# A change to a kernel

A Trainium2 kernel in raw Bass for eight cores. Each change is traced through the code before it is run; then its result is given, and at the end why.

## The kernel

This version passes the check below. Parts that the changes do not touch are left out, as marked.

~~~python
import concourse.bass as bass
from concourse import mybir
from contextlib import ExitStack
import numpy as np
F32 = mybir.dt.float32
BF16 = mybir.dt.bfloat16
ALU = mybir.AluOpType
ACT = mybir.ActivationFunctionType
AXX = mybir.AxisListType.X
B, L, D = 8, 512, 128
H, DK, CH = 4, 32, 32
NCH = L // CH
FIR_S, FIR_L = 5, 64
NS = 16
NT = L // 128
TAPS = 5
NF = L // 2 + 3
NC = NF + 4
NE, HE = 8, 64
PAD = 4
# ... lines 21 to 26 stand in the diff
    p = np.arange(128)
# ... lines 28 to 81 left out
for _name, _v in shape_tables().items():
    TAT[_name] = (_n, _v.shape[1])
    _n += _v.shape[1]
# ... lines 85 to 98 stand in the diff
        n[0] += 1
        ins.then_inc(sem, 1)
        eng.wait_ge(sem, n[0])
    return link
class Mem:
    def __init__(self, nc, ctx):
        sb = lambda n, s, d=F32: ctx.enter_context(nc.sbuf_tensor(n, s, d))
        self.w = sb("weights", [128, WCOLS])
        self.t = sb("tables", [128, TCOLS])
# ... lines 108 to 112 left out
        self.small = sb("small", [128, 128])
# ... lines 114 to 117 left out
        self.xd = sb("x_experts", [128, L])
        self.hd = sb("h_experts", [128, L])
        self.work = sb("work", [128, 76, L])
        self.rows = nc.dram_tensor("scan_rows", (4, 128, 2 * L), F32)
        self.dft = self.work[:, DWORK:DWORK + 5, :].rearrange("p a n -> p (a n)")[:, 0:2 * NT * NF].rearrange("p (a t n) -> p a t n", a=2, t=NT)
        self.fw = self.work[:, DWORK + 5:DWORK + 25, :].rearrange("p (t k) n -> p t k n", t=TAPS)
# ... lines 124 to 131 stand in the diff
    def W(self, name):
        a, n = WAT[name]
        return self.w[:, a:a + n]
    def T(self, name):
        a, n = TAT[name]
        return self.t[:, a:a + n]
    def s(self, i):
        return self.work[:, i, :]
# ... lines 140 to 143 left out
    def __init__(self, m, h):
        self.m, self.h_no, self.L, self.NT = m, h, L // 2, NT // 2
        self.cols = slice(self.L * h, self.L * h + self.L)
        self.ones, self.small, self.sel, self.W, self.T = m.ones, m.small, m.sel, m.W, m.T
        self.xd, self.hd = m.xd[:, self.cols], m.hd[:, self.cols]
        self.ps = [m.ps[4 * h + i % 4][:, 0:self.L] for i in range(8)]
    def s(self, i):
        return self.m.work[:, i, self.cols]
# ... lines 152 to 157 left out
        _, i, p = due.pop(due.index(min(due, key=lambda x: x[:2])))
# ... lines 159 to 161 left out
class Stream:
    def __init__(self, *stages, pace=1.0):
        self.stages, self.pace = stages, pace
        self.engines = [e for e in COMPUTE if any(e in progs for _, (_, progs) in stages)]
    def program(self, engine, eng, sems, met):
        for i, (start, (_, progs)) in enumerate(self.stages):
            if i and engine in self.engines:
# ... lines 169 to 188 stand in the diff
    yield 0
    if loaded:
        pe.wait_ge(m.loads["x"], 16)
# ... lines 192 to 233 left out
    prep, sm = prep_of(m), m.small
    AT = 45
    def vector(v, S):
        yield AT
        link = linker(v, S["chain"])
# ... lines 239 to 264 left out
    def scalar(a, S):
        yield AT + 1
        a.wait_ge(S["sp_in"], 1)
        nc.scalar.activation(sm[:, 90:91], sm[:, 89:90], ACT.Exp).then_inc(S["exps"], 1)
        nc.scalar.activation(sm[:, 93:97], m.W("res"), ACT.Exp, scale=-1.0).then_inc(S["exps"], 1)
        nc.scalar.activation(sm[:, 97:98], m.W("sw"), ACT.Exp, scale=-1.0).then_inc(S["exps"], 1)
        nc.scalar.activation(sm[:, 23:87], m.W("Alog"), ACT.Exp).then_inc(S["exps"], 1)
        a.wait_ge(S["exps"], 4)
        nc.scalar.activation(sm[:, 91:92], sm[:, 90:91], ACT.Ln, bias=sm[:, 122:123]).then_inc(S["exps"], 2)
        a.wait_ge(S["projected"], 1)
        nc.scalar.activation(m.inp_basis[:, :], m.ps[7][:, 0:256], ACT.Copy)
        yield AT + 60
        a.wait_ge(S["decay_rows"], 1)
        nc.scalar.activation(m.a_rep[:, :], m.ps[5][:, 0:64], ACT.Copy)
# ... lines 279 to 288 left out
        rates = sm[:, 23:87].rearrange("p (a g r) -> p a g r", a=4, r=4)
        for b in range(4):
            for r in range(4):
                last = nc.tensor.matmul(m.ps[5][32 * r:32 * r + 32, 16 * b:16 * b + 16], m.T("ident")[:, 32 * b:32 * b + 32], rates[:, :, :, r], start=True, stop=True)
        last.then_inc(S["decay_rows"], 1)
    def gpsimd(g, S):
        yield 0
        g.wait_ge(m.loads["tables"], 16)
        nc.gpsimd.tensor_copy(m.sel[:, 0:8, :].rearrange("p q (r c) -> p (q r) c", c=32), m.T("ident_st").unsqueeze(2).to_broadcast([128, 32, 32]))
        nc.gpsimd.tensor_copy(m.sel[:, 8:16, :].rearrange("p n (e c) -> p (n e) c", e=2), m.T("ident")[:, 0:16].unsqueeze(2).to_broadcast([128, 16, 64]))
# ... lines 299 to 303 left out
AU = 10
# ... lines 305 to 310 stand in the diff
def st_over_chunks(mask):
    return mask.unsqueeze(1).to_broadcast([128, NCH, 32])
def l0_inputs(nc, m, d):
# ... lines 314 to 356 left out
    def vector(v, S):
        yield 0
        link = linker(v, S["chain"])
# ... lines 360 to 387 left out
        nc.vector.transpose(m.s(KT), m.s(KN))
# ... lines 389 to 395 stand in the diff
    GRP = NCH // 2
    gcol = lambda g: slice(256 * g, 256 * g + 256)
# ... lines 398 to 408 left out
    halves = lambda bank: m.ps[bank][:, :].rearrange("p (a t) -> p a t", a=2)
    QK = m.work[:, QN:KB + 1:KB - QN, :]
    R = m.work[:, KBT:KBT + 2, :]
    XR = m.work[:, XR_ST:XR_ST + 2, :]
# ... lines 413 to 419 stand in the diff
        multiplied = [0]
# ... lines 421 to 427 stand in the diff
            if multiplied[0] == PE_TAPS:
# ... lines 429 to 497 left out
    def vector(v, S):
        yield 0
        link = linker(v, S["link"])
# ... lines 501 to 519 left out
            link(nc.vector.tensor_tensor(ch(m.s(XST)[:, gc]), ch(m.s(ZST)[:, gc]), gmask("ident_st"), ALU.add))
# ... lines 521 to 528 left out
                nc.vector.tensor_tensor(ch(m.s(ZST)[:, gc]), ch(m.s(WST)[:, gc]), gmask("ident_st"), ALU.add).then_inc(S["z_plus"], 1)
# ... lines 530 to 552 left out
            nc.vector.scalar_tensor_tensor(ch(m.s(XTST)[:, gc]), ch(m.s(XST)[:, gc]), -1.0, gmask("ident_st"), ALU.mult, ALU.add).then_inc(S["pt"], 1)
# ... lines 554 to 570 left out
        nc.vector.tensor_tensor(m.s(FL), m.s(FL), m.ps[FIR_PS][:, :], ALU.add).then_inc(S["fir_sum"], 1)
# ... lines 572 to 578 stand in the diff
            a.wait_ge(S["nat"], g + 1)
            nc.scalar.activation(m.s(ATT_ST)[:, gcol(g)], halves(GRAM_PS[g])[:, 0, :], ACT.Copy).then_inc(S["att_sb"], 1)
# ... lines 581 to 589 left out
        for g in range(2):
            a.wait_ge(S["pt"], g + 1)
            n0, n1 = GRP * g, min(GRP * g + GRP, NCH - 1)
            nc.scalar.activation(m.s(ST_ALL)[:, 32 * n0 + 32:32 * n1 + 32], halves(KWU_PS[g])[:, 1, 0:32 * (n1 - n0)], ACT.Copy).then_inc(S["ku_sb"], 1)
        for g in range(2):
            a.wait_ge(S["g_st"], g + 1)
# ... lines 596 to 605 stand in the diff
def l0_gate(nc, m):
    vs = m.work[:, VS:VS + 2, :].rearrange("p a n -> p (a n)")[:, 64:64 + L]
    streams = (m.s(SHORT), m.s(FL), m.s(DELTA), vs)
# ... lines 609 to 645 left out
            last = nc.tensor.transpose(m.ps[1][0:16, 128 * t:128 * t + 128], pr[:, 16 * t:16 * t + 16], m.T("ident"))
# ... lines 647 to 657 left out
    def scalar(a, S):
# ... lines 659 to 686 left out
        nc.scalar.activation(m.s(T2), m.s(T2), ACT.Exp, scale=-0.5).then_inc(S["o_rstd"], 1)
    def vector(v, S):
# ... lines 689 to 694 stand in the diff
        nc.vector.tensor_tensor(m.s(ST)[32:48, :], m.ps[2][0:16, :], m.s(M2)[0:16, :], ALU.subtract).then_inc(S["stats"], 1)
# ... lines 696 to 730 left out
    def tensor(pe, S):
        yield 0
        yield from ln_tensor(nc, pe, S, m, m.x[:, :], (0, 1, 2), (0, 1))
        pe.wait_ge(S["h_ready"], 1)
        for i in range(2):
            nc.tensor.matmul(m.ps[2 + i][:, :], m.mixw[:, 2 * i, :], m.h, start=True, stop=False)
            nc.tensor.matmul(m.ps[2 + i][:, :], m.mixw[:, 2 * i + 1, :], m.hp[:, PAD - 1:PAD - 1 + L], start=False, stop=True).then_inc(S["rk"], 1)
        yield 16
        pe.wait_ge(S["k_act"], 1)
        nc.tensor.matmul(m.ps[4][:, :], m.W("Wvf"), m.s(K2), start=True, stop=True).then_inc(S["kv"], 1)
    def scalar(a, S):
        yield 0
        yield from ln_scalar(nc, a, S, m, (0, 1, 2), (0, 1))
        yield 11
        a.wait_ge(S["rk"], 1)
        nc.scalar.activation(m.s(R), m.ps[2][:, :], ACT.Tanh, scale=0.5).then_inc(S["r"], 1)
        a.wait_ge(S["rk"], 2)
        nc.scalar.activation(m.s(K), m.ps[3][:, :], ACT.Relu).then_inc(S["relu"], 1)
    def vector(v, S):
        yield 0
        yield from ln_vector(nc, v, S, m, m.x[:, :], m.h, (0, 1, 2), (0, 1))
        yield 15
        v.wait_ge(S["relu"], 1)
        nc.vector.tensor_tensor(m.s(K2), m.s(K), m.s(K), ALU.mult).then_inc(S["k_act"], 1)
        yield 17
        v.wait_ge(S["kv"], 1)
        v.wait_ge(S["r"], 1)
        nc.vector.scalar_tensor_tensor(m.s(R), m.s(R), 1.0, m.ps[4][:, :], ALU.add, ALU.mult).then_inc(S["rv"], 1)
        v.wait_ge(S["rv"], 1)
        nc.vector.scalar_tensor_tensor(m.x[:, :], m.s(R), 0.5, m.x[:, :], ALU.mult, ALU.add)
    return "ffn", {"tensor": tensor, "vector": vector, "scalar": scalar}
C_PC = 3
C_X1, C_ZS, C_ROWS = 4, 8, 10
C_XT, C_XP, C_T = 18, 20, 23
C_ACC = 33
C_CREP, C_H, C_DBU, C_HC = 0, (4, 5, 31), (22, 75), 23
C_XC = (18, 19, 20, 21)
C_YQ, C_U = 35, 35
YW = NC + 4
# ... lines 770 to 777 stand in the diff
    xt = m.work[:, C_XT:C_XT + 2, :].rearrange("p a n -> p (a n)")
    pc = m.work[:, C_PC, :].bitcast(BF16).rearrange("p (e n) -> p e n", e=2)
    i4 = [(e, k) for e in range(2) for k in range(2)]
    yq, xt4 = channel_spectra(m), xt.rearrange("p (t c) -> p t c", t=NT)
    SPLIT, SKIP = ((28, 29), (27, 30)), 0
    def near(r):
        y = yq[:, 2 * r:2 * r + 2, :]
        return [(m.combos[:, q, 2 * r:2 * r + 2, :], y[:, :, 2 + off:2 + off + NC], y[:, :, 2 - off:2 - off + NC], op)
                for q, (off, op) in enumerate([(o, op) for op in (ALU.add, ALU.subtract) for o in (1, 2)])]
# ... lines 787 to 794 left out
    def tensor(pe, S):
# ... lines 796 to 827 left out
        for i, (e, k) in enumerate(i4):
# ... lines 829 to 834 stand in the diff
        for k in range(2):
# ... lines 836 to 857 left out
        for pair in ((0, 1), (2, 3)):
# ... lines 859 to 867 left out
    def vector(v, S):
        yield 0
        link = linker(v, S["chain"])
# ... lines 871 to 886 left out
        link(nc.vector.memset(yq[:, 2:4, YW - 2:YW], 0.0))
        v.wait_ge(S["spectra"], 4)
# ... lines 889 to 895 stand in the diff
        yield 34
# ... lines 897 to 900 left out
        for i in range(4):
            yield 39 + i
            if i == 2:
                v.wait_ge(S["xd"], 2)
                split(nc.vector, link, 1)
# ... lines 906 to 917 stand in the diff
        nc.gpsimd.memset(yq[:, 0:2, 0:2], 0.0)
        link(nc.gpsimd.memset(yq[:, 0:2, YW - 2:YW], 0.0))
        g.wait_ge(S["spectra"], 2)
# ... lines 921 to 927 stand in the diff
            g.wait_ge(S["skip"], 2 * k + 2)
# ... lines 929 to 941 stand in the diff
# ... lines 942 to 945 left out
# ... lines 946 to 952 stand in the diff
    h_of, dbu_of = (lambda i: hs[i % len(hs)]), (lambda i: dbus[i % len(dbus)])
    da_of = lambda i: m.ps[DA_PS[i % 2]]
    units = ([("conv", o, part) for o in range(4) for part in ("odd", "even")]
             + [("chan", t, 0) for t in range(NT)] + [("time", j, part) for j in range(4) for part in ("odd", "even")])
    CONV, CHAN, TIME = 0, 8, 12
    width = {"conv": NC, "chan": L, "time": HALF}
    bank = lambda i: m.ps[UNIT_PS[i % 2]]
# ... lines 960 to 970 stand in the diff
        odd = b == "odd"
# ... lines 972 to 997 stand in the diff
            spent += cost(x)
            if closes(x):
# ... lines 1000 to 1022 stand in the diff
            _, e, ng, _ = tile_of(GROUP * g)
            if g >= 2:
                pe.wait_ge(S["dbu"], GROUP * (g - 1))
            nc.tensor.matmul(m.ps[B_PS[g % 2]][:, :], m.sel[0:96, ng, :], pc[0:96, e, :], start=True, stop=True).then_inc(S["b_rows"], 1)
        def c_rows(g):
            _, e, ng, _ = tile_of(GROUP * g)
# ... lines 1029 to 1041 stand in the diff
            g = i // GROUP
# ... lines 1043 to 1045 left out
            for unit, first, end in plan[i]:
# ... lines 1047 to 1049 left out
                for j in range(first, end):
# ... lines 1051 to 1059 stand in the diff
        def c_copy(g):
            a.wait_ge(S["c_rows"], g + 1)
            if g >= 2:
                a.wait_ge(S["hc"], GROUP * (g - 1))
            nc.scalar.activation(m.s(C_CREP + g % 2), m.ps[C_PS][:, :], ACT.Copy).then_inc(S["c_sb"], 1)
# ... lines 1065 to 1071 stand in the diff
                out = m.s(C_TH[p % 2])[:, 0:w]
# ... lines 1073 to 1081 left out
        def finish(i):
            kind, p, _ = units[i]
            th = m.s(C_TH[p % 2])
            if kind == "conv":
                a.wait_ge(S["combined"], p + 1)
                nc.scalar.activation(th, xc(p), ACT.Tanh, bias=m.small[:, 104 + p:105 + p], scale=0.5).then_inc(S["tanh"], 1)
                a.wait_ge(S["tanh"], p + 1)
                nc.scalar.activation(xc(p), xc(p), ACT.Identity, bias=m.W("fftb")[:, p:p + 1]).then_inc(S["gated"], 1)
# ... lines 1090 to 1096 stand in the diff
                if i >= 2:
# ... lines 1098 to 1106 left out
            for unit in ends[i - LEAVE] if i >= LEAVE else []:
# ... lines 1108 to 1117 stand in the diff
            if ng == 0:
                v.wait_ge(*loaded(i))
# ... lines 1120 to 1123 left out
        for i in range(TILE_COUNT):
            if i + 1 < TILE_COUNT:
                dbu(i + 1)
            _, e, _, _ = tile_of(i)
            v.wait_ge(S["dbu"], i + 1)
            v.wait_ge(S["da"], i + 1)
            if i >= len(hs):
# ... lines 1131 to 1141 stand in the diff
        def combine(unit):
            kind, p, _ = units[unit]
            odd, out = m.s(C_TH[p % 2]), xc(p)
# ... lines 1145 to 1150 left out
            nc.gpsimd.tensor_tensor(out[:, 0:HALF], out[:, 0:HALF], odd[:, 0:HALF], plus).then_inc(S["combined"], 1)
        def finish(unit):
# ... lines 1153 to 1160 stand in the diff
                    g.wait_ge(S["summed"], i - 7)
                nc.gpsimd.tensor_tensor(hc(i), h_of(i), m.s(C_CREP + i // GROUP % 2), ALU.mult).then_inc(S["hc"], 1)
            for unit in evens(i - LEAVE, ("conv", "time")):
# ... lines 1164 to 1215 stand in the diff
TILES = 4
# ... lines 1217 to 1219 left out
def l1_route(nc, m):
    NT, L = m.NT, m.L
    tok = m.s(SG)
    lg, mx, eq, m2, pk = tok[:, 0:8 * NT], tok[:, 32:32 + NT], tok[:, 40:40 + 8 * NT], tok[:, 36:36 + NT], tok[:, 128:128 + 32 * NT]
    picked, total = tok[:, 76:76 + NT], tok[:, 80:80 + NT]
# ... lines 1225 to 1243 left out
            last = nc.tensor.transpose(m.ps[6][0:32, 128 * t:128 * t + 128], pk[:, 32 * t:32 * t + 32], m.T("ident"))
# ... lines 1245 to 1275 left out
        link = linker(v, S["chain"])
# ... lines 1277 to 1306 left out
    col = {"a": 0, "b": 1, "g": 2}
    place = {"a": SA, "g": SG}
    bank = lambda i: m.ps[i % TILES]
    HALT_TILE = 5
    outs = [[(w, s) for w in kinds for s in range(3)] for kinds in ("bg", "bag")]
    before = (0, len(outs[0]))
# ... lines 1313 to 1375 left out
        link = linker(v, S["chain"])
        bias = lambda s: m.W("s2b")[:, 1:2] if s == 0 else m.small[:, 125:126]
# ... lines 1378 to 1429 left out
def l1_refine(nc, m, out_dram):
    H0, RES, OUT = HID, HM, HM + 1
    def tensor(pe, S):
        yield 0
        for k in range(2):
            nc.tensor.matmul(m.ps[5 + k][:, :], m.W("r1")[:, 128 * k:128 * k + 128], m.s(INT), start=True, stop=True).then_inc(S["hid"], 1)
        yield 3
        for k in range(2):
            pe.wait_ge(S["gelu"], k + 1)
            last = nc.tensor.matmul(m.ps[7][:, :], m.W("r2")[:, 128 * k:128 * k + 128], m.s(H0 + k), start=(k == 0), stop=(k == 1))
        last.then_inc(S["refined"], 1)
    def scalar(a, S):
        yield 1
        for k in range(2):
            a.wait_ge(S["hid"], k + 1)
            nc.scalar.activation(m.s(H0 + k), m.ps[5 + k][:, :], ACT.Gelu, bias=m.W("r1b")[:, k:k + 1]).then_inc(S["gelu"], 1)
    def vector(v, S):
        yield 0
        nc.vector.tensor_tensor(m.s(RES), m.xd, m.hd, ALU.add).then_inc(S["res"], 1)
        yield 6
        v.wait_ge(S["refined"], 1)
        nc.vector.tensor_scalar(m.s(OUT), m.ps[7][:, :], m.W("r2b"), m.W("iw"), ALU.add, ALU.mult).then_inc(S["scaled"], 1)
        v.wait_ge(S["scaled"], 1)
        v.wait_ge(S["res"], 1)
        nc.vector.tensor_tensor(m.xd, m.s(OUT), m.s(RES), ALU.add).then_inc(S["done"], 1)
    def sync(sp, S):
        yield 8
        sp.wait_ge(S["done"], 1)
        sp.dma_start(out_dram[:, :, m.cols].rearrange("o c t -> (o c) t"), m.xd).then_inc(m.m.stores[m.h_no], 16)
        sp.wait_ge(m.m.stores[m.h_no], 16)
    return f"refine{m.h_no}", {"tensor": tensor, "vector": vector, "scalar": scalar, "sync": sync}
# ... lines 1461 to 1495 stand in the diff
        for name in ("dft", "inverse_dft"):
# ... lines 1497 to 1516 stand in the diff
    A = lambda n: g["L0_attn_" + n]
    F = lambda n: g["L0_ffn_" + n]
    C = lambda n: g["L1_attn_" + n]
    E = lambda n: g["L1_ffn_" + n]
    z = lambda *s: np.zeros(s, np.float32)
    rows = lambda a: np.tile(np.reshape(a, (1, -1)), (128, 1))
# ... lines 1523 to 1583 left out
    fw = C("fft_conv_w").transpose(2, 1, 0)
# ... lines 1585 to 1608 left out
~~~

## The check

Each version is built for the chip and then run in the instruction-level simulator with its race detector on. The run must end, and the outputs must be finite and agree with the reference within bounds. A version can fail by a data race, a semaphore race, a deadlock, NaN or inf, wrong values, a read of memory that it has not written, or a refusal by the build. The simulator fills memory that was never written with NaN and refuses most reads of bytes that still belong to an earlier tile.

## Change 1, to the kernel above

~~~diff
--- before.py
+++ after.py
@@ -21,6 +21,7 @@
 DWORK = 39
 SP_CAP = 40.0
 LAG = 14
+STAGE_SEMS = 34
 GELU_TANH = "gelu_and_others"
 LN_EXP = "natural_log_exp_and_others"
 def shape_tables():
@@ -85,14 +86,25 @@
 TCOLS = _n
 LOADS = ("x", "prep", "taps", "tables", "w_first", "w_rest", "basis", "taps_fft", "edges", "dft", "inverse_dft")
 W_FIRST = WAT["inp"][0]
-REPS = ((6, 7), (73, 74), (10, 11), (12, 13), (14, 15), (16, 17))
+REPS = ((73, 74), (10, 11), (12, 13), (14, 15), (6, 7), (16, 17))
 MOVES = tuple(f"out{i}" for i in range(4)) + tuple(f"in{i}" for i in range(len(REPS)))
+MARKS = ("diag", "delta", "du")
 class Sems(dict):
     def __init__(self, nc, stack, stage):
         self.nc, self.stack, self.stage = nc, stack, stage
     def __missing__(self, name):
         self[name] = self.stack.enter_context(self.nc.semaphore(f"{self.stage}_{name}"))
         return self[name]
+class StageSems(dict):
+    def __init__(self, pool):
+        self.pool = pool
+    def __missing__(self, name):
+        self[name] = self.pool[len(self)]
+        return self[name]
+    def numbers(self):
+        nums = [x.num for x in self.pool]
+        assert sorted(nums) == list(range(min(nums), max(nums) + 1))
+        return range(min(nums), max(nums) + 1)
 def linker(eng, sem):
     n = [0]
     def link(ins):
@@ -124,8 +136,8 @@
         self.combos = self.work[:, DWORK + 25:DWORK + 34, :].rearrange("p a n -> p (a n)")[:, 0:16 * NC].rearrange("p (q k n) -> p q k n", q=4, k=4)
         self.loads = Sems(nc, ctx, "loaded")
         self.stores = Sems(nc, ctx, "stored")
-        self.moved = Sems(nc, ctx, "moved")
-        for names, group in ((LOADS, self.loads), (range(2), self.stores), (MOVES, self.moved)):
+        self.moved, self.marks = Sems(nc, ctx, "moved"), Sems(nc, ctx, "mark")
+        for names, group in ((LOADS, self.loads), (range(2), self.stores), (MOVES, self.moved), (MARKS, self.marks)):
             for name in names:
                 group[name]
         self.ps = [ctx.enter_context(nc.psum_tensor(f"ps{i}", [128, 512], F32)) for i in range(8)]
@@ -169,20 +181,34 @@
                 yield start
                 eng.drain().then_inc(met, 1)
                 eng.wait_ge(met, i * len(self.engines))
+                if isinstance(sems[i], StageSems):
+                    eng.drain()
+                if isinstance(sems[i - 1], StageSems) and engine == "gpsimd":
+                    eng.sem_clear(sems[i - 1].numbers())
+            elif i and engine in progs:
+                yield start
+                eng.wait_ge(met, i * len(self.engines))
+                if isinstance(sems[i], StageSems):
+                    eng.drain()
             if engine in progs:
                 for t in progs[engine](eng, sems[i]):
                     yield start + self.pace * t
+def stage_sems(nc, stack, stream, count):
+    if "gpsimd" not in stream.engines or len(stream.stages) == 1:
+        return [Sems(nc, stack, name) for _, (name, _) in stream.stages]
+    pools = [[stack.enter_context(nc.semaphore(f"pool{side}_{i}")) for i in range(count)] for side in range(2)]
+    return [StageSems(pools[i % 2]) for i in range(len(stream.stages))]
 def run_block(nc, *streams):
     streams = [x if isinstance(x, Stream) else Stream((0, x)) for x in streams]
     with ExitStack() as st:
-        sems = [[Sems(nc, st, name) for _, (name, _) in x.stages] for x in streams]
+        sems = [stage_sems(nc, st, x, STAGE_SEMS) for x in streams]
         mets = [st.enter_context(nc.semaphore(f"stage_met_{i}")) for i in range(len(streams))]
         with nc.Block() as block:
             for engine, open_ in (("sync", block.sync), ("tensor", block.tensor), ("vector", block.vector),
                                   ("scalar", block.scalar), ("gpsimd", block.gpsimd)):
                 if any(engine in progs for x in streams for _, (_, progs) in x.stages):
                     open_(lambda eng, engine=engine: emit(eng, [x.program(engine, eng, sems[i], mets[i]) for i, x in enumerate(streams)]))
-        nums = [x.num for group in sems for S in group for x in S.values()] + [x.num for x in mets]
+        nums = [x.num for group in sems for S in group for x in (S.pool if isinstance(S, StageSems) else S.values())] + [x.num for x in mets]
         nc.gpsimd.sem_clear(range(min(nums), max(nums) + 1))
         nc.all_engine_barrier()
 def ln_tensor(nc, pe, S, m, x, scr, banks, loaded=0):
@@ -305,6 +331,8 @@
 XR_ST, WU_ST = 0, 9
 SHORT, DELTA, FL = 8, 5, 14
 DIAG = 20
+def diagonals(m):
+    return m.work[:, DIAG:DIAG + PE_TAPS // 4 + 1, :].rearrange("p a (k c) -> p (a k) c", c=128)
 FIR_BETWEEN = {"gram": 8, "z": 2, "y": 2, "xr": 2, "axr": 2, "wu": 3, "kwu": 3}
 PE_TAPS_BETWEEN = {"z": 2, "y": 2, "xr": 4, "axr": 4, "wu": 4, "kwu": 4}
 PE_TAPS = 3 * (PE_TAPS_BETWEEN["z"] + PE_TAPS_BETWEEN["y"]) + sum(PE_TAPS_BETWEEN[w] for w in ("xr", "axr", "wu", "kwu"))
@@ -389,7 +417,16 @@
         nc.vector.transpose(m.s(KBT), m.s(KB))
         v.wait_ge(m.loads["tables"], 16)
         v.wait_ge(m.loads["w_first"], 16)
-    return "qkv", {"sync": sync, "tensor": tensor, "vector": vector, "scalar": scalar}
+    def gpsimd(g, S):
+        yield 18
+        diag = diagonals(m)
+        g.wait_ge(m.loads["tables"], 16)
+        g.wait_ge(m.loads["w_first"], 16)
+        for first, end in ((0, PE_TAPS // 2), (PE_TAPS // 2, PE_TAPS)):
+            w = m.W("fir_l")[:, FIR_L - PE_TAPS + first:FIR_L - PE_TAPS + end]
+            shape = [128, end - first, 128]
+            nc.gpsimd.tensor_tensor(diag[:, first:end, :], m.T("ident").unsqueeze(1).to_broadcast(shape), w.unsqueeze(2).to_broadcast(shape), ALU.mult).then_inc(m.marks["diag"], 1)
+    return "qkv", {"sync": sync, "tensor": tensor, "vector": vector, "scalar": scalar, "gpsimd": gpsimd}
 def l0_delta(nc, m):
     vp = m.work[:, VS:VS + 2, :].rearrange("p a n -> p (a n)")
     cols = lambda n: slice(32 * n, 32 * n + 32)
@@ -413,7 +450,7 @@
     WU = m.work[:, WU_ST:WU_ST + 2, :]
     low, high = m.T("row_low")[:, 0:1], m.T("row_high")[:, 0:1]
     FIR_PS = 6
-    diag = m.work[:, DIAG:DIAG + PE_TAPS // 4 + 1, :].rearrange("p a (k c) -> p (a k) c", c=128)
+    diag = diagonals(m)
     tap_input = lambda n, k: vp[:, 64 - (n - 1) + k:64 - (n - 1) + k + L]
     def tensor(pe, S):
         yield 0
@@ -421,7 +458,7 @@
         def long_taps(k):
             for j in range(multiplied[0], multiplied[0] + k):
                 if j == 0 or j == PE_TAPS // 2:
-                    pe.wait_ge(S["diag"], 1 + (j > 0))
+                    pe.wait_ge(m.marks["diag"], 1 + (j > 0))
                 last = nc.tensor.matmul(m.ps[FIR_PS][:, :], diag[:, j, :], tap_input(FIR_L, FIR_L - PE_TAPS + j),
                                         start=(j == 0), stop=(j == PE_TAPS - 1))
             multiplied[0] += k
@@ -572,7 +609,7 @@
         v.wait_ge(S["o"], 1)
         v.wait_ge(S["au_sb"], 2)
         link(nc.vector.tensor_tensor(m.s(AU)[:, 32:L], m.s(AU)[:, 32:L], m.ps[GS_PS][:, 32:L], ALU.add))
-        nc.vector.transpose(m.s(DELTA), m.s(AU))
+        nc.vector.transpose(m.s(DELTA), m.s(AU)).then_inc(m.marks["delta"], 1)
     def scalar(a, S):
         yield 0
         for g in range(2):
@@ -596,10 +633,6 @@
             nc.scalar.activation(m.s(AU)[:, gcol(g)], halves(AWU_PS[g])[:, 1, :], ACT.Copy).then_inc(S["au_sb"], 1)
     def gpsimd(g_, S):
         yield 0
-        for first, end in ((0, PE_TAPS // 2), (PE_TAPS // 2, PE_TAPS)):
-            w = m.W("fir_l")[:, FIR_L - PE_TAPS + first:FIR_L - PE_TAPS + end]
-            shape = [128, end - first, 128]
-            nc.gpsimd.tensor_tensor(diag[:, first:end, :], m.T("ident").unsqueeze(1).to_broadcast(shape), w.unsqueeze(2).to_broadcast(shape), ALU.mult).then_inc(S["diag"], 1)
         g_.wait_ge(S["att_sb"], 2)
         nc.gpsimd.tensor_tensor(ch(m.s(ATT_ST)), ch(m.s(ATT_ST)), st_over_chunks(m.T("causal_st")), ALU.mult).then_inc(S["attn"], 1)
     return "delta", {"tensor": tensor, "vector": vector, "scalar": scalar, "gpsimd": gpsimd}
@@ -689,6 +722,7 @@
         yield 0
         link = linker(v, S["chain"])
         nc.vector.memset(m.s(ST), 0.0).then_inc(S["st_zero"], 1)
+        yield 13
         v.wait_ge(S["st_zero"], 1)
         v.wait_ge(S["mean_sq"], 1)
         v.wait_ge(S["stats"], 3)
@@ -770,8 +804,20 @@
 def channel_spectra(m):
     return m.work[:, C_YQ:C_YQ + 3, :].rearrange("p a n -> p (a n)")[:, 0:4 * YW].rearrange("p (k n) -> p k n", k=4)
 C_TH = (2, 32)
+ROW_ORDER = [2 * e + k for k in range(2) for e in range(2)]
+def load_rows(sp, m, q):
+    i, b, buf = ROW_ORDER[q // 4], q % 4, q % len(REPS)
+    pair = m.work[:, REPS[buf][0]:REPS[buf][1] + 1, :].rearrange("p a n -> p (a n)")
+    for r in range(4):
+        sp.dma_start(pair[32 * r:32 * r + 32, :], m.rows[i, 32 * b:32 * b + 32, :]).then_inc(m.moved[f"in{buf}"], 16)
 delta_of = lambda m, i: m.s(C_ROWS + 2 * i)
 du_of = lambda m, i: m.s(C_ROWS + 2 * i + 1)
+CONV_Q = {"odd": ((3, 4), (0, 1, 2)), "even": ((0, 1, 2), (3, 4))}
+UNIT_PS = (6, 7)
+def conv_products(m, o, part):
+    yq, col = channel_spectra(m), slice(128 * o, 128 * o + 128)
+    near = lambda q, k: m.combos[:, q - 1, k, :] if q else yq[:, k, 2:2 + NC]
+    return [(m.fw[:, (2, 1, 0, 3, 4)[q], k, col], near(q, k)) for k in range(4) for q in CONV_Q[part][k // 2]]
 def l1_inputs(nc, m):
     XZ_PS, XT_PS, XDBL_PS, DT_PS, DFT_PS = (2, 3, 4, 0), (1, 2), (3, 1), (2, 4, 0, 3), (5, 6, 7, 5)
     xp = m.work[:, C_XP:C_XP + 3, :].rearrange("p a n -> p (a n)")[:, 0:2 * (L + 8)].rearrange("p (k n) -> p k n", k=2)
@@ -829,6 +875,16 @@
             pe.wait_ge(S["xd"], e + 1)
             nc.tensor.matmul(m.ps[DT_PS[i]][:, :], m.W("dtproj")[:, 256 * e + 128 * k:256 * e + 128 * k + 128], m.s(C_T + 8 + e),
                              start=True, stop=True).then_inc(S["dt"], 1)
+        yield 40
+        pe.wait_ge(S["spectra"], 4)
+        for part, bank in zip(("odd", "even"), UNIT_PS):
+            ps = conv_products(m, 0, part)
+            for j, (w, y) in enumerate(ps):
+                if part == "odd" and j == 0:
+                    pe.wait_ge(S["near0"], 4)
+                if part == "odd" and j == 4:
+                    pe.wait_ge(S["near1"], 4)
+                nc.tensor.matmul(m.ps[bank][:, 0:NC], w, y, start=(j == 0), stop=(j == len(ps) - 1))
     def scalar(a, S):
         yield 0
         yield from ln_scalar(nc, a, S, m, (0, 1, 2), (0, 1))
@@ -889,7 +945,7 @@
         y = yq[:, 2:4, :]
         link(nc.vector.tensor_scalar(y[:, :, 2 + NF:6 + NF], y[:, :, 6:2:-1], -1.0, None, ALU.mult))
         for out, a, b, op in near(1):
-            nc.vector.tensor_tensor(out, a, b, op)
+            nc.vector.tensor_tensor(out, a, b, op).then_inc(S["near1"], 1)
         v.wait_ge(S["xz_used"], 4)
         for k in range(2):
             link(nc.vector.tensor_reduce(m.small[:, 100 + k:101 + k], m.s(C_ZS + k), AXX, ALU.max))
@@ -906,12 +962,25 @@
             v.wait_ge(S["sp_ln"], i + 1)
             nc.vector.scalar_tensor_tensor(delta_of(m, i), m.ps[DT_PS[i]][:, :], m.W("dtb")[:, i:i + 1], m.s(C_T + i), ALU.add, ALU.max).then_inc(S["delta"], 1)
             v.wait_ge(S["delta"], i + 1)
-            nc.vector.tensor_tensor(du_of(m, i), delta_of(m, i), m.s(C_X1 + i), ALU.mult).then_inc(S["du"], 1)
+            nc.vector.tensor_tensor(du_of(m, i), delta_of(m, i), m.s(C_X1 + i), ALU.mult).then_inc(m.marks["du"], 1)
     def sync(sp, S):
-        for i in range(4):
-            yield 40 + i
-            sp.wait_ge(S["du"], i + 1)
+        def store(i):
+            sp.wait_ge(m.marks["du"], i + 1)
             sp.dma_start(m.rows[i, :, :].rearrange("p (a n) -> p a n", a=2), m.work[:, C_ROWS + 2 * i:C_ROWS + 2 * i + 2, :]).then_inc(m.moved[f"out{i}"], 16)
+        yield 40
+        store(0)
+        store(1)
+        sp.wait_ge(m.moved["out0"], 16)
+        load_rows(sp, m, 0)
+        load_rows(sp, m, 1)
+        yield 42
+        store(2)
+        sp.wait_ge(m.moved["out1"], 16)
+        load_rows(sp, m, 2)
+        yield 43
+        store(3)
+        sp.wait_ge(m.moved["out2"], 16)
+        load_rows(sp, m, 3)
     def gpsimd(g, S):
         yield 0
         link = linker(g, S["pool_chain"])
@@ -921,7 +990,7 @@
         y = yq[:, 0:2, :]
         link(nc.gpsimd.tensor_copy(y[:, :, 2 + NF:6 + NF], y[:, :, 6:2:-1]))
         for out, a, b, op in near(0):
-            nc.gpsimd.tensor_tensor(out, a, b, op)
+            nc.gpsimd.tensor_tensor(out, a, b, op).then_inc(S["near0"], 1)
         g.wait_ge(S["xd"], 1)
         split(nc.gpsimd, link, 0)
         for k in range(2):
@@ -929,13 +998,12 @@
             nc.gpsimd.tensor_tensor(m.s(C_ACC + k), m.s(C_ACC + k), m.s(SKIP + k), ALU.add)
     return "proj", {"sync": sync, "tensor": tensor, "vector": vector, "scalar": scalar, "gpsimd": gpsimd}
 def l1_core(nc, m):
-    yq = channel_spectra(m)
     pc = m.work[:, C_PC, :].bitcast(BF16).rearrange("p (e n) -> p e n", e=2)
     u = m.work[:, C_U:C_U + 4, :]
     xc = lambda o: m.s(C_XC[o])
     sq = xc
     HALF = L // 2 + 1
-    DA_PS, B_PS, C_PS, SUM_PS, UNIT_PS = (0, 1), (2, 3), 4, 5, (6, 7)
+    DA_PS, B_PS, C_PS, SUM_PS, OUT_PS = (0, 1), (2, 3), 4, 5, 6
     TILE_COUNT, GROUP = 64, 4
     GROUPS = TILE_COUNT // GROUP
     PHASES = [(k, e) for k in range(2) for e in range(2)]
@@ -946,7 +1014,7 @@
     rep_no = lambda i: 4 * (i // 16) + i % 4
     last_tile = lambda q: 16 * (q // 4) + 12 + q % 4
     pair_of = lambda i: REPS[rep_no(i) % len(REPS)]
-    loaded = lambda i: (m.moved[f"in{rep_no(i) % len(REPS)}"], 16 * (rep_no(i) // len(REPS) + 1))
+    loaded = lambda i: (m.moved[f"in{rep_no(i) % len(REPS)}"], 64 * (rep_no(i) // len(REPS) + 1))
     hs = (m.s(C_H[0]), m.s(C_H[1]), m.s(C_H[2]), m.xd[:, :])
     dbus = (m.s(C_DBU[0]), m.s(C_DBU[1]), m.hd[:, :])
     hc = lambda i: m.s(C_HC + i % 8)
@@ -960,11 +1028,7 @@
     def products(i):
         kind, a, b = units[i]
         if kind == "conv":
-            col = slice(128 * a, 128 * a + 128)
-            near = lambda q, k: m.combos[:, q - 1, k, :] if q else yq[:, k, 2:2 + NC]
-            sums, diffs = (0, 1, 2), (3, 4)
-            qs = (diffs, sums) if b == "odd" else (sums, diffs)
-            return [(m.fw[:, (2, 1, 0, 3, 4)[q], k, col], near(q, k)) for k in range(4) for q in qs[k // 2]]
+            return conv_products(m, a, b)
         if kind == "chan":
             return [(xc(k)[:, 128 * a:128 * a + 128], m.inv[:, k, :]) for k in range(4)]
         c, r = a // 2, a % 2
@@ -972,26 +1036,27 @@
         col = 128 * c + 256 * (r != odd)
         return [(u[:, t, col:col + 128], m.dft[:, int(odd), t, 0:HALF]) for t in range(NT)]
     cut = lambda unit, size: [(unit, j, min(j + size, len(products(unit)))) for j in range(0, len(products(unit)), size)]
-    order = [(CONV, 0, 4), (CONV + 1, 0, 6), (CONV, 4, 10), (CONV + 1, 6, 10)]
-    order += [x for i in range(CONV + 2, CHAN) for x in cut(i, 5)]
+    EARLY = 2
+    order = [x for i in range(CONV + EARLY, CHAN) for x in cut(i, 5)]
     order += [(CHAN, 0, 2), (CHAN + 1, 0, 2), (CHAN, 2, 3), (CHAN + 1, 2, 3), (CHAN, 3, 4), (CHAN + 1, 3, 4)]
     order += [x for i in range(CHAN + 2, len(units)) for x in cut(i, 2)]
     closes = lambda x: x[2] == len(products(x[0]))
     LEAVE, FINISH = 1, 3
     def operands(unit, first, end):
         kind = units[unit][0]
-        free = [("unit_out", unit - 1, unit - 2, LEAVE + 1)] if unit >= 2 and first == 0 else []
+        free = [("unit_out", unit - 1, unit - 2, LEAVE + 1)] if first == 0 else []
         if kind == "chan":
             return free + [("xc", end, 2 * end - 1, FINISH + 3)]
         if kind == "time":
             return free + [("unit_out", CHAN + end, CHAN + end - 1, LEAVE + 2)]
         return free
     cost = lambda x: (x[2] - x[1]) * width[units[x[0]][0]]
-    total, spent, ended, todo = sum(map(cost, order)), 0, {}, list(order)
+    total, spent, ended, todo = sum(map(cost, order)), 0, {u_: -1 for u_ in range(EARLY)}, list(order)
+    SPECTRAL_END = 52
     plan = []
     for i in range(TILE_COUNT):
         plan.append([])
-        share = total * min(1, (i + 1) / (TILE_COUNT - 8))
+        share = total * min(1, (i + 1) / SPECTRAL_END)
         while todo and spent + cost(todo[0]) / 2 <= share and all(ended.get(u_, i) + lag <= i for _, _, u_, lag in operands(*todo[0])):
             x = todo.pop(0)
             plan[-1].append(x)
@@ -1000,23 +1065,27 @@
                 ended[x[0]] = i
     assert not todo, (todo, plan[-1])
     LAST = TILE_COUNT + FINISH
-    ends = [[x[0] for x in p if closes(x)] for p in plan] + [[] for _ in range(LAST)]
+    ends = [[u_ for u_ in range(len(units)) if ended[u_] == i] for i in range(TILE_COUNT)] + [[] for _ in range(LAST)]
+    ends[0] = list(range(EARLY)) + ends[0]
+    squared = [ended[TIME + 4 * k + 3] + FINISH for k in range(2)]
+    POWER, MAG, STATS, RSTD, RATE, OUT, PROJ = (1, 2, 3, 4, 5, 6, 7)
+    step = lambda what, k: squared[k] + what
+    assert step(PROJ, 1) < TILE_COUNT, squared
+    HALF_SUM = TILE_COUNT // 2 + 6
+    sm = m.small
+    area = m.s(DWORK + 33)[:, 256:400]
+    stat = lambda what, k: area[:, 8 * what + k:8 * what + k + 1]
     evens = lambda i, kinds: [x for x in ends[i] if i >= 0 and units[x][0] in kinds and units[x][2] == "even"] if i >= 0 else []
     def sync(sp, S):
         yield 0
-        for q in range(4 * len(PHASES)):
-            k, e = PHASES[q // 4]
-            i, b, buf = 2 * e + k, q % 4, q % len(REPS)
-            sp.wait_ge(m.moved[f"out{i}"], 16)
-            if q < len(REPS):
-                if buf >= 2:
-                    sp.wait_ge(m.moved[f"out{buf - 2}"], 16)
-            else:
+        sp.wait_ge(S["halves"], 1)
+        for q in range(4, 4 * len(PHASES)):
+            if q == 5:
+                sp.wait_ge(m.moved["out3"], 16)
+            if q >= len(REPS):
                 sp.wait_ge(S["dbu"], last_tile(q - len(REPS)) + 1)
                 sp.wait_ge(S["da"], last_tile(q - len(REPS)) + 1)
-            rows = m.rows[i, 32 * b:32 * b + 32, :].unsqueeze(0).to_broadcast([4, 32, 2 * L])
-            pair = REPS[buf]
-            sp.dma_start(m.work[:, pair[0]:pair[1] + 1, :].rearrange("p a n -> p (a n)"), rows).then_inc(m.moved[f"in{buf}"], 16)
+            load_rows(sp, m, q)
     def tensor(pe, S):
         yield 0
         def b_rows(g):
@@ -1029,13 +1098,22 @@
             if g:
                 pe.wait_ge(S["c_sb"], g)
             nc.tensor.matmul(m.ps[C_PS][:, :], m.sel[0:96, 4 + ng, :], pc[0:96, e, :], start=True, stop=True).then_inc(S["c_rows"], 1)
+        def skip(k):
+            if k:
+                pe.wait_ge(S["y"], 1)
+            nc.tensor.matmul(m.ps[SUM_PS][:, :], m.T("ident"), m.s(C_ACC + k), start=True, stop=False)
+        def project(k, what, first=False, last=False):
+            return nc.tensor.matmul(m.ps[OUT_PS][:, :], m.W("outp")[:, 128 * k:128 * k + 128], what, start=first, stop=last)
         def add(g):
-            if g == GROUPS // 2:
-                pe.wait_ge(S["half_summed"], 1)
+            if g in (0, GROUPS // 2):
+                skip(int(g > 0))
             for i in range(GROUP * g, GROUP * g + GROUP):
-                pe.wait_ge(S["hc"], i + 1)
+                if i < TILE_COUNT - 1:
+                    pe.wait_ge(S["hc"], i + 1)
+                else:
+                    pe.wait_ge(S["hc_last"], 1)
                 q = slice(32 * (i % 4), 32 * (i % 4) + 32)
-                nc.tensor.matmul(m.ps[SUM_PS][q, :], m.T("ident_st"), hc(i), start=(i % 32 < 4), stop=(i % 32 >= 28)).then_inc(S["summed"], 1)
+                nc.tensor.matmul(m.ps[SUM_PS][q, :], m.T("ident_st"), hc(i), start=False, stop=(i % 32 >= 28)).then_inc(S["summed"], 1)
         b_rows(0)
         c_rows(0)
         for i in range(TILE_COUNT):
@@ -1051,9 +1129,20 @@
                     last = nc.tensor.matmul(bank(unit)[:, 0:width[units[unit][0]]], ps[j][0], ps[j][1], start=(j == 0), stop=(j == len(ps) - 1))
                 if end == len(ps):
                     last.then_inc(S["unit"], 1)
+            for k in range(2):
+                if i == step(PROJ, k):
+                    if k == 0:
+                        pe.wait_ge(S["unit_out"], len(units))
+                    pe.wait_ge(S["branch"], k + 1)
+                    project(k, sq(2 * k), first=(k == 0))
+                    if k:
+                        pe.wait_ge(S["y"], 1)
+                        project(0, m.s(C_ACC))
             if i % GROUP == 2 and g:
                 add(g - 1)
         add(GROUPS - 1)
+        pe.wait_ge(S["y"], 2)
+        project(1, m.s(C_ACC + 1), last=True).then_inc(S["proj"], 1)
     def scalar(a, S):
         yield 0
         a.wait_ge(S["halves"], 1)
@@ -1065,7 +1154,8 @@
         def leave(i):
             kind, p, b = units[i]
             w = width[kind]
-            a.wait_ge(S["unit"], i + 1)
+            if i >= EARLY:
+                a.wait_ge(S["unit"], i + 1 - EARLY)
             if kind == "chan":
                 out = u[:, p, :]
             elif b == "odd":
@@ -1090,7 +1180,22 @@
                 nc.scalar.activation(th, th, ACT.Identity, bias=m.small[:, 108:109], scale=0.5).then_inc(S["gated"], 1)
             else:
                 a.wait_ge(S["combined"], 4 + p + 1)
-                nc.scalar.activation(sq(p), sq(p), ACT.Square)
+                nc.scalar.activation(sq(p), sq(p), ACT.Square).then_inc(S["squares"], 1)
+        def magnitude(k):
+            if k == 0:
+                nc.scalar.preload_act_table_set(LN_EXP)
+            a.wait_ge(S["power"], k + 1)
+            nc.scalar.activation(sq(2 * k), sq(2 * k), ACT.Ln, bias=m.small[:, 109:110]).then_inc(S["mag_log"], 1)
+            a.wait_ge(S["mag_log"], k + 1)
+            nc.scalar.activation(sq(2 * k), sq(2 * k), ACT.Exp, scale=0.5).then_inc(S["mag"], 1)
+        def rstd(k):
+            a.wait_ge(S["stats"], k + 1)
+            nc.scalar.activation(stat(2, k), stat(1, k), ACT.Ln, bias=m.small[:, 120:121], scale=sm[:, 116 + k:117 + k]).then_inc(S["std_log"], 1)
+            a.wait_ge(S["std_log"], k + 1)
+            nc.scalar.activation(stat(3, k), stat(2, k), ACT.Exp, scale=-0.5).then_inc(S["rstd"], 1)
+        def branch(k):
+            a.wait_ge(S["rates"], k + 1)
+            nc.scalar.activation(sq(2 * k), sq(2 * k), ACT.Identity, bias=stat(6, k), scale=stat(4, k)).then_inc(S["branch"], 1)
         for i in range(LAST):
             if i < TILE_COUNT:
                 k, e, ng, b = tile_of(i)
@@ -1108,10 +1213,20 @@
                 leave(unit)
             for unit in evens(i - FINISH, ("conv", "time")):
                 finish(unit)
+            for k in range(2):
+                for what, do in ((MAG, magnitude), (RSTD, rstd), (OUT, branch)):
+                    if i == step(what, k):
+                        do(k)
     def vector(v, S):
         yield 0
-        nc.vector.tensor_scalar(m.small[:, 104:108], m.W("fftb"), 0.5, None, ALU.mult)
-        nc.vector.memset(m.small[:, 108:109], 0.5).then_inc(S["halves"], 1)
+        nc.vector.tensor_scalar(sm[:, 104:108], m.W("fftb"), 0.5, None, ALU.mult)
+        nc.vector.memset(sm[:, 109:110], 1e-30)
+        nc.vector.memset(sm[:, 108:109], 0.5).then_inc(S["halves"], 1)
+        link = linker(v, S["chain"])
+        link(nc.vector.tensor_scalar(sm[:, 102:104], sm[:, 100:102], -1.0, None, ALU.mult))
+        nc.vector.tensor_tensor(sm[:, 114:116], sm[:, 100:102], sm[:, 102:104], ALU.max)
+        nc.vector.tensor_tensor(sm[:, 118:120], sm[:, 100:102], sm[:, 102:104], ALU.min)
+        nc.vector.tensor_tensor(sm[:, 116:118], sm[:, 100:102], sm[:, 100:102], ALU.mult).then_inc(S["peaks"], 1)
         def dbu(i):
             _, _, ng, _ = tile_of(i)
             v.wait_ge(S["b_rows"], i // GROUP + 1)
@@ -1131,11 +1246,24 @@
                 v.wait_ge(S["hc"], i - len(hs) + 1)
             s = slice(None) if e == 0 else slice(None, None, -1)
             nc.vector.tensor_tensor_scan(h_of(i)[:, s], da_of(i)[:, s], dbu_of(i)[:, s], 0.0, ALU.mult, ALU.add).then_inc(S["h"], 1)
-            if i == TILE_COUNT // 2 + 6:
+            if i == HALF_SUM:
                 v.wait_ge(S["summed"], TILE_COUNT // 2)
-                nc.vector.tensor_tensor(m.s(C_ACC), m.s(C_ACC), m.ps[SUM_PS][:, :], ALU.add).then_inc(S["half_summed"], 1)
+                nc.vector.tensor_tensor(m.s(C_ACC), m.s(C_ZS), m.ps[SUM_PS][:, :], ALU.mult).then_inc(S["y"], 1)
+            for k in range(2):
+                if i == step(STATS, k):
+                    v.wait_ge(S["mag"], k + 1)
+                    nc.vector.bn_stats(area[:, 64 + 8 * k:70 + 8 * k], sq(2 * k)).then_inc(S["bn"], 1)
+                    v.wait_ge(S["bn"], k + 1)
+                    nc.vector.bn_aggr(area[:, k:k + 9:8], area[:, 64 + 8 * k:70 + 8 * k]).then_inc(S["stats"], 1)
+        last = TILE_COUNT - 1
+        v.wait_ge(S["h"], last + 1)
+        v.wait_ge(S["c_sb"], GROUPS)
+        v.wait_ge(S["summed"], last - 7)
+        nc.vector.tensor_tensor(hc(last), h_of(last), m.s(C_CREP + (GROUPS - 1) % 2), ALU.mult).then_inc(S["hc_last"], 1)
         v.wait_ge(S["summed"], TILE_COUNT)
-        nc.vector.tensor_tensor(m.s(C_ACC + 1), m.s(C_ACC + 1), m.ps[SUM_PS][:, :], ALU.add)
+        nc.vector.tensor_tensor(m.s(C_ACC + 1), m.s(C_ZS + 1), m.ps[SUM_PS][:, :], ALU.mult).then_inc(S["y"], 1)
+        v.wait_ge(S["proj"], 1)
+        nc.vector.tensor_tensor(m.xd[:, :], m.x[:, :], m.ps[OUT_PS][:, :], ALU.add)
     def gpsimd(g, S):
         yield 0
         link = linker(g, S["pool_chain"])
@@ -1153,8 +1281,17 @@
             _, p, _ = units[unit]
             g.wait_ge(S["gated"], 2 * p + 2)
             nc.gpsimd.tensor_tensor(xc(p), xc(p), m.s(C_TH[p % 2]), ALU.mult).then_inc(S["xc"], 1)
+        def power(k):
+            g.wait_ge(S["squares"], 2 * k + 2)
+            nc.gpsimd.tensor_tensor(sq(2 * k), sq(2 * k), sq(2 * k + 1), ALU.add).then_inc(S["power"], 1)
+        def rates(k):
+            g.wait_ge(S["rstd"], k + 1)
+            nc.gpsimd.tensor_tensor(stat(4, k), stat(3, k), sm[:, 114 + k:115 + k], ALU.mult)
+            link(nc.gpsimd.tensor_tensor(stat(5, k), stat(3, k), sm[:, 118 + k:119 + k], ALU.mult))
+            nc.gpsimd.tensor_tensor(stat(6, k), stat(5, k), stat(0, k), ALU.mult).then_inc(S["rates"], 1)
+        g.wait_ge(S["peaks"], 1)
         for i in range(LAST):
-            if i < TILE_COUNT:
+            if i < TILE_COUNT - 1:
                 g.wait_ge(S["h"], i + 1)
                 g.wait_ge(S["c_sb"], i // GROUP + 1)
                 if i >= 8:
@@ -1164,52 +1301,12 @@
                 combine(unit)
             for unit in evens(i - FINISH, ("conv",)):
                 finish(unit)
+            for k in range(2):
+                if i == step(POWER, k):
+                    power(k)
+                if i == step(RATE, k):
+                    rates(k)
     return "scan", {"sync": sync, "tensor": tensor, "vector": vector, "scalar": scalar, "gpsimd": gpsimd}
-def l1_output(nc, m):
-    sq = lambda i: m.s(C_XC[i])
-    sm = m.small
-    def vector(v, S):
-        yield 0
-        link = linker(v, S["chain"])
-        for k in range(2):
-            nc.vector.tensor_tensor(sq(2 * k), sq(2 * k), sq(2 * k + 1), ALU.add).then_inc(S["power"], 1)
-        for k in range(2):
-            link(nc.vector.tensor_tensor(m.s(C_ACC + k), m.s(C_ACC + k), m.s(C_ZS + k), ALU.mult))
-        link(nc.vector.tensor_scalar(sm[:, 102:104], sm[:, 100:102], -1.0, None, ALU.mult))
-        link(nc.vector.tensor_tensor(sm[:, 100:102], sm[:, 100:102], sm[:, 102:104], ALU.max))
-        for k in range(2):
-            v.wait_ge(S["mag"], k + 1)
-            link(nc.vector.bn_stats(m.s(0)[:, 0:6], sq(2 * k)))
-            link(nc.vector.bn_aggr(m.s(0)[:, 8 + 2 * k:10 + 2 * k], m.s(0)[:, 0:6]))
-            z, mean, var = sm[:, 100 + k:101 + k], m.s(0)[:, 8 + 2 * k:9 + 2 * k], m.s(0)[:, 9 + 2 * k:10 + 2 * k]
-            link(nc.vector.tensor_tensor(var, var, z, ALU.mult))
-            link(nc.vector.tensor_tensor(var, var, z, ALU.mult))
-            nc.vector.tensor_scalar(m.s(0)[:, 16 + k:17 + k], var, 1e-5, None, ALU.add).then_inc(S["var"], 1)
-        for k in range(2):
-            v.wait_ge(S["std"], k + 1)
-            z, mean = sm[:, 100 + k:101 + k], m.s(0)[:, 8 + 2 * k:9 + 2 * k]
-            r = m.s(0)[:, 20 + k:21 + k]
-            link(nc.vector.reciprocal(r, m.s(0)[:, 18 + k:19 + k]))
-            link(nc.vector.tensor_tensor(r, r, z, ALU.mult))
-            link(nc.vector.tensor_scalar(sq(2 * k), sq(2 * k), mean, r, ALU.subtract, ALU.mult))
-            nc.vector.tensor_tensor(m.s(C_ACC + k), m.s(C_ACC + k), sq(2 * k), ALU.add).then_inc(S["y"], 1)
-        v.wait_ge(S["proj"], 1)
-        nc.vector.tensor_tensor(m.xd[:, :], m.x[:, :], m.ps[0][:, :], ALU.add)
-    def scalar(a, S):
-        yield 0
-        for k in range(2):
-            a.wait_ge(S["power"], k + 1)
-            nc.scalar.activation(sq(2 * k), sq(2 * k), ACT.Sqrt).then_inc(S["mag"], 1)
-        for k in range(2):
-            a.wait_ge(S["var"], k + 1)
-            nc.scalar.activation(m.s(0)[:, 18 + k:19 + k], m.s(0)[:, 16 + k:17 + k], ACT.Sqrt).then_inc(S["std"], 1)
-    def tensor(pe, S):
-        yield 0
-        for k in range(2):
-            pe.wait_ge(S["y"], k + 1)
-            last = nc.tensor.matmul(m.ps[0][:, :], m.W("outp")[:, 128 * k:128 * k + 128], m.s(C_ACC + k), start=(k == 0), stop=(k == 1))
-        last.then_inc(S["proj"], 1)
-    return "mout", {"tensor": tensor, "vector": vector, "scalar": scalar}
 MASK, WGT, RF, HID, HM = DWORK, DWORK + 4, DWORK + 6, DWORK + 7, DWORK + 12
 INT, VEL, HALT = DWORK + 16, DWORK + 17, DWORK + 18
 SG, SA, SPT, XM, ACCV, TA = DWORK + 19, DWORK + 22, DWORK + 25, DWORK + 28, DWORK + 29, DWORK + 30
@@ -1461,35 +1558,36 @@
 def fold_weights(nc, m, d):
     rows = lambda r: m.fw[:, :, r, :]
     RE_LOW, IM_HIGH, IM_LOW, RE_HIGH = range(4)
-    AT = 60
+    AT = 144
     tap = lambda t: m.fw[:, t, :, :]
     TAP_PAIRS = ((1, 3), (0, 4))
     def gpsimd(g, S):
         yield AT
         g.wait_ge(m.loads["taps_fft"], 16)
+        g.wait_ge(m.marks["delta"], 1)
         nc.gpsimd.tensor_tensor(rows(RE_HIGH), rows(RE_LOW), rows(RE_HIGH), ALU.subtract).then_inc(S["differences"], 1)
         nc.gpsimd.tensor_tensor(rows(IM_HIGH), rows(IM_HIGH), rows(IM_LOW), ALU.subtract).then_inc(S["differences"], 1)
-        yield AT + 15
+        yield AT + 9
         g.wait_ge(m.loads["edges"], 32)
         g.wait_ge(S["sums"], 2)
         for lo, hi in TAP_PAIRS:
             nc.gpsimd.tensor_tensor(tap(hi), tap(hi), tap(lo), ALU.subtract).then_inc(S["tap_differences"], 1)
     def vector(v, S):
         for i, (low, high, op) in enumerate(((RE_LOW, RE_HIGH, ALU.subtract), (IM_LOW, IM_HIGH, ALU.add))):
-            yield AT + 12 + 7 * i
+            yield AT + 5 * i
             v.wait_ge(S["differences"], i + 1)
             nc.vector.scalar_tensor_tensor(rows(low), rows(low), 2.0, rows(high), ALU.mult, op).then_inc(S["sums"], 1)
         for i, (lo, hi) in enumerate(TAP_PAIRS):
-            yield AT + 33 + 7 * i
+            yield AT + 16 + 5 * i
             v.wait_ge(S["tap_differences"], i + 1)
             nc.vector.scalar_tensor_tensor(tap(lo), tap(lo), 2.0, tap(hi), ALU.mult, ALU.add)
     def scalar(a, S):
-        yield AT + 26
+        yield AT + 25
         a.wait_ge(S["sums"], 2)
         a.wait_ge(m.loads["edges"], 32)
         nc.scalar.activation(tap(2), tap(2), ACT.Copy, scale=2.0)
     def sync(sp, S):
-        yield AT + 15
+        yield AT + 9
         sp.wait_ge(S["sums"], 2)
         for i, r in enumerate((RE_HIGH, IM_HIGH)):
             sp.dma_start(m.fw[0:1, :, r, :], d["edge"][i:i + 1, :].rearrange("o (t n) -> o t n", t=TAPS)).then_inc(m.loads["edges"], 16)
@@ -1497,20 +1595,16 @@
             sp.wait_ge(m.loads[name], 16)
     return "fold", {"sync": sync, "gpsimd": gpsimd, "vector": vector, "scalar": scalar}
 def build(nc, d, out):
-    AT = (38, 142, 195, 215)
+    AT = (38, 142, 195, 215, 270)
     with ExitStack() as ctx:
         m = Mem(nc, ctx)
         def mixing_stages():
             return Stream((0, l0_inputs(nc, m, d)), (AT[0], l0_delta(nc, m)), (AT[1], l0_gate(nc, m)),
-                          (AT[2], l0_ffn(nc, m)), (AT[3], l1_inputs(nc, m)))
-        def scan_stages():
-            run_block(nc, l1_core(nc, m))
-            run_block(nc, l1_output(nc, m))
+                          (AT[2], l0_ffn(nc, m)), (AT[3], l1_inputs(nc, m)), (AT[4], l1_core(nc, m)))
         def expert_stages(h, start):
             v = Half(m, h)
             return Stream((start, l1_route(nc, v)), (start + 34, l1_steps(nc, v)), (start + 80, l1_refine(nc, v, out)))
         run_block(nc, mixing_stages(), constants(nc, m), fold_weights(nc, m, d))
-        scan_stages()
         run_block(nc, expert_stages(0, 0), expert_stages(1, LAG))
 def lay_out(inputs, np):
     g = {k: np.asarray(v) for k, v in inputs.items()}
~~~

### Trace

**Step 1. The diff, hunk by hunk.**
- `STAGE_SEMS = 34`, `StageSems`, `stage_sems`: streams with GpSimd and several stages use two alternating pools of 34 semaphores.
- `REPS` is reordered, and `marks` holds diag, delta and du.
- `program`: second drain, GpSimd clears the previous pool, the sync engine gets its own stage wait.
- Diagonals (slots 20 to 27) move from delta to qkv at tick 18.
- Gate gets `yield 13`.
- `load_rows`: four DMAs per buffer, the first four buffers loaded in proj.
- Conv units 0 and 1 run in proj, banks 6 and 7, with `near0`/`near1`.
- Scan: `EARLY`, a new plan, skip through PE into bank 5, spectral norm and projection inside scan, bank 6.
- `l1_output` goes; fold moves to AT 144; scan becomes stage 5 at 270.

**Step 2. Pool clearing.** Can a clear hit a pending wait? Every compute engine does `eng.drain().then_inc(met, 1)`, then waits for `i * len(engines)`. GpSimd then clears pool `(i-1)%2`, which stage i+1 uses next. Its own met increment for i+1 comes after the clear, so no increment of i+1 precedes it. The sync engine adds nothing to met, so a sync wait on S in stage i-1 would be exposed. In proj that wait is now on `m.marks["du"]`, never cleared here. Stage 5 sync waits met >= 25, and its pool is cleared only after the block. The qkv sync body is left out.

**Step 3. Pool size.** Printed scan names are halves, peaks, chain, pool_chain, b_rows, dbu, da, h, hc, hc_last, c_rows, c_sb, summed, y, unit, unit_out, combined, tanh, gated, xc, squares, power, mag_log, mag, bn, stats, std_log, rstd, rates, branch, proj: 31. That is below 34. Delta's full list is left out. The total falls well under the 256 that the Trainium skill's overview gives.

**Step 4. Diagonals.** GpSimd waits for tables and w_first, the same loads vector waits on at the end of qkv. PE_TAPS = 3·4 + 16 = 28, so 28·128 columns fill slots 20 to 26. PE waits `m.marks["diag"]` 1 and 2. Whether qkv uses slots 20 to 26 after tick 18 is in left-out lines.

**Step 5. Fold.** GpSimd starts at 144, after its stage-2 boundary at 142. It waits for delta, which vector increments earlier. Vector at 144 waits differences 1, sync at 153 waits sums 2, and GpSimd at 153 waits edges 32: no cycle. The last write of `fw` is scalar at 169. Does proj's PE read `fw` unordered? The compute writers drain at 195 and 215 before PE enters proj, and scalar and GpSimd wait for the edge DMAs first. It is ordered.

**Step 6. Early conv.** Odd products are k=0: q 3,4; k=1: q 3,4; then j=4 is k=2. So near0 covers j 0 to 3, and near1 is awaited at j=4. Each loop increments four times. Banks 6 and 7 were DFT banks, and `spectra` 4 precedes; its producer is left out. No unit increment follows, and `leave` skips the wait for i < 2, but the PE drain and met close that.

**Step 7. Row loads.** q=0 goes to slots 73,74 after out0. q=1 goes to 10,11, the source of out0. q=2 goes to 12,13 after out1, q=3 to 14,15 after out2. All read rows[0]. q=4 goes to 6,7 in scan, with i=2 stored already; X1 readers ended with proj. q=5 goes to 16,17 after out3. q=6 waits dbu and da of tile 12. Four DMAs add 64, and `loaded` waits 64·n, a full total, so the skill's warning on sharing a DMA semaphore in flight does not bite: the next generation waits for the users of the last.

**Step 8. Inverse DFT.** PE in scan has no wait for `inverse_dft`, and the old block end is gone. The sync engine waits for it in fold at 153, before it issues in0. Vector's `dbu` waits in0, and PE's `b_rows(2)` waits dbu 4. The channel units come near tile 25, so the load is ordered transitively.

**Step 9. The plan.** Costs are conv 6·10·263 = 15780, chan 8192, time 8224, total 32196, 619 per tile. Unit 7 ends at 24; (CHAN,3,4) needs 30 and its share arrives at 30. Unit 11 ends at 37, so the second piece of unit 12 falls at 40. Unit 14 starts at 42, unit 15 ends at 44, unit 17 at 48. Unit 19 starts at 50 (48+2) and ends at 51. `todo` empties. squared = [47, 54], and step(PROJ,1) = 61 < 64.

**Step 10. Deadlock around projection.** PE at tile 54 waits unit_out 20, and scalar leaves unit 19 at 52. branch 1 comes from scalar at 53, from rates at GpSimd 52, rstd at 51, stats at 50, mag at 49, power at 48, squares at 47. GpSimd at 52 waits summed 45, and PE did add(11) at 50, giving 48. For k=1 the sequence is 55, 56, 57, 58, 59, 60, 61; GpSimd at 59 needs summed 52, and add(13) at 58 gave 56. It advances.

**Step 11. Bank 5.** `skip(0)` starts the bank over 128 partitions, later adds use start=False in each quadrant, so bits stay set. At 38 `skip(1)` waits y 1; vector at 38 waits summed 32, delivered by add(7) at PE 34. The old half_summed stood in the same places. Vector overwrites C_ACC after summed 32, behind PE's read in order.

**Step 12. Bank 6.** The first projection follows all unit_out, so no unit reuses the bank. Other open groups are in other banks. `proj` comes with the last matmul, then vector reads.

**Step 13. Last tile.** hc(63) is slot 30, last held by tile 55, and vector waits summed 56, h 64 and c_sb 16. h_of(63) is `m.xd`; its final write comes after proj, thus after the hc matmul.

**Step 14. Arithmetic.** skip + sums, times ZS, matches the old (ACC + sum)·z. bn_aggr writes columns k and k+8, stat 0 and stat 1. Ln(var·z² + bias) then Exp(-0.5) is rstd; rates give |z|·r and -|z|·r·mean, so Identity gives (x-mean)·r·|z|. Square root by Ln and Exp with bias 1e-30 stays finite. Column 120 must hold the epsilon, whose writer is left out. `area` begins at column 256 of slot 72, while combos stop at 4208 - 4096 = 112. GpSimd touches only SBUF there. The set LN_EXP is loaded at 49, after the last Tanh; the remaining Exp, Square, Identity and Copy are fillers or in it.

**Step 15. Weighing.** No printed line yields a certain fault. The residual risks are slots 20 to 26 in qkv, delta's name count, column 120 and the left-out qkv sync body. The riskiest new access is PE reading `m.inv` without a wait of its own, closed by `sp.wait_ge(m.loads[name], 16)` ahead of the row loads. The forecast is a pass.

Verdict before the run: it passes the check (chance of passing: 76 in 100).

### Result

The version passed the check.

## Why change 1 passed

A near version failed with a data race:

~~~text
RaceCondition: Single-core race (core 0)
WRITE(work) without proper synchronization with prior op READ(work) which is Activation instruction #89, but this WRITE is only synchronized with Activation instructions through #88. The current op is SDMA packets on HWDGE queue of SP (qSPDynamicHW) engines 0,1,2,3 (#32 on engine 0).
Prior Instruction I-2775 : ACT Activation wait:S[moved_in0]>=64 out=[dt.float32@ps0_set:[[512, 128], [1, 512]]] in=[dt.float32@work_set+37376:[[38912, 128], [1, 512]], 0, dt.float32@decay_rates_set:[[64, 128], [1, 1]], 0] func=ActivationFunctionType.Exp  update:S[pool1_1]++1
[cut]
~~~

From that version to this one:

~~~diff
--- before.py
+++ after.py
@@ -182,4 +182,6 @@
                 eng.drain().then_inc(met, 1)
                 eng.wait_ge(met, i * len(self.engines))
+                if isinstance(sems[i], StageSems):
+                    eng.drain()
                 if isinstance(sems[i - 1], StageSems) and engine == "gpsimd":
                     eng.sem_clear(sems[i - 1].numbers())
@@ -187,4 +189,6 @@
                 yield start
                 eng.wait_ge(met, i * len(self.engines))
+                if isinstance(sems[i], StageSems):
+                    eng.drain()
             if engine in progs:
                 for t in progs[engine](eng, sems[i]):
@@ -1075,17 +1079,12 @@
     def sync(sp, S):
         yield 0
-        for q in range(4 * len(PHASES)):
-            k, e = PHASES[q // 4]
-            i, b, buf = 2 * e + k, q % 4, q % len(REPS)
-            sp.wait_ge(m.moved[f"out{i}"], 16)
-            if q < len(REPS):
-                if buf >= 2:
-                    sp.wait_ge(m.moved[f"out{buf - 2}"], 16)
-            else:
+        sp.wait_ge(S["halves"], 1)
+        for q in range(4, 4 * len(PHASES)):
+            if q == 5:
+                sp.wait_ge(m.moved["out3"], 16)
+            if q >= len(REPS):
                 sp.wait_ge(S["dbu"], last_tile(q - len(REPS)) + 1)
                 sp.wait_ge(S["da"], last_tile(q - len(REPS)) + 1)
-            rows = m.rows[i, 32 * b:32 * b + 32, :].unsqueeze(0).to_broadcast([4, 32, 2 * L])
-            pair = REPS[buf]
-            sp.dma_start(m.work[:, pair[0]:pair[1] + 1, :].rearrange("p a n -> p (a n)"), rows).then_inc(m.moved[f"in{buf}"], 16)
+            load_rows(sp, m, q)
     def tensor(pe, S):
         yield 0
~~~

The weak place is the hand-over of the row buffers from proj to scan. Proj already calls `load_rows(sp, m, 0)` to `load_rows(sp, m, 3)`. Scan must therefore start with the fifth load, and `for q in range(4, 4 * len(PHASES)):` does so. From q=6 on, each reload waits for `dbu` and `da` of `last_tile(q - len(REPS))`, so q=6 waits for 13 of each.

The near version kept `for q in range(4 * len(PHASES)):` in scan. Its q=0 waits only for `out0`, already met, and writes slots 73 and 74 again. Proj's four DMAs already satisfy `moved_in0>=64`, so ACT may be reading.

The message fits. Offset 37376 is 73·512, slot 73. `pool1_1` is likely `da`, the second name that sync used there. Activation #89 is therefore likely tile 0's Exp. The write was ordered with ACT only through #88, likely the stage boundary.

The rule comes from the message and the code: a refill that sync issues needs a wait that covers the last compute reader, such as `dbu` and `da` for q=6, or `met` behind the drains for q=4. The two added drains do not supply that wait; what else they guard is not shown. The old loop's single 16 on `in4` would also miss the 64 that `loaded` asks for (not run).

On a chip. No chip run of this version is shown, and a pass in the simulator leaves that open.

The trace in hindsight. The forecast was right. Step 7 decided it: first loads in proj, q=4 in scan, and q=6 behind tile 12.

Step 2 is false in "Stage 5 sync waits met >= 25". The same step says sync adds nothing to `met`, which leaves four compute engines, so 5·4 = 20.

The plan in step 9 recounts correctly (32196, 47, 54, 61), as do steps 10, 11 and 13.

Steps 3, 4, 6 and 14 rested partly on left-out lines. For this build and simulation the pass settles delta's name count, slots 20 to 26 in qkv, the `spectra` order and column 120. The left-out qkv sync body raised no report either.

To carry over. When a buffer's first DMA loads move into an earlier stage, check that the later loop starts past them, that every refill waits for the last reader of that buffer, and that the semaphore totals match the new number of DMAs.
